# A change to a kernel

A Trainium2 kernel in raw Bass. Each change is traced through the code before it is run; then its result is given, and at the end why.

## The inputs

From the reference program:

~~~python
kernel_name = 'mk_sandwich_d1_jaxref_r8_f3b1ac'
~~~

The reference program's inputs, by name, type and shape:

~~~text
L0_attn_hidden_states: float32 [2, 512, 512]
L0_attn_in_proj_w: float32 [10304, 512]
L0_attn_conv_weight: float32 [6144, 4]
L0_attn_conv_bias: float32 [6144]
L0_attn_dt_bias: float32 [64]
L0_attn_A_log: float32 [64]
L0_attn_D: float32 [64]
L0_attn_norm_weight: float32 [4096]
L0_attn_out_proj_w: float32 [512, 4096]
L0_ffn_gate_q: int32 [1792, 512]
L0_ffn_gate_s: float32 [1792, 4]
L0_ffn_up_q: int32 [1792, 512]
L0_ffn_up_s: float32 [1792, 4]
L0_ffn_down_q: int32 [512, 1792]
L0_ffn_down_s: float32 [512, 14]
~~~

## The kernel

This version passes the check below. Parts that the changes do not touch are left out, as marked.

~~~python
from contextlib import ExitStack
import concourse.bass as bass
from concourse import mybir
F32 = mybir.dt.float32
F32R = mybir.dt.float32r
I32 = mybir.dt.int32
ALU = mybir.AluOpType
ACT = mybir.ActivationFunctionType
P = 128
DM = 512
NB, L = 2, 512
T = NB * L
NH, HD, NS = 64, 64, 128
NG = 8
HG = NH // NG
Q = 128
NC = L // Q
NT = T // Q
KT = DM // P
GW = HG * HD
CT = GW // P
NTILE = 2 + 2 * CT
NCONV = 2 + CT
TAPS = 4
NPAR = NCONV * (TAPS + 1) + 2 * CT
PD, PNW = NCONV * (TAPS + 1), NCONV * (TAPS + 1) + CT
# ... lines 27 to 29 left out
NU = NB * NG
DT, WE, CUM, DEC = range(4)
TILES = [(True, 0), (True, 1), (True, 2), (False, 0), (True, 3), (True, 4), (True, 5), (False, 1), (False, 2), (False, 3)]
# ... lines 33 to 38 left out
def tiles_in_part(p, rounds):
    return [r - p for r in rounds if 0 <= r - p < NT]
def tiles_up_to(n, conv):
    return sum(k == conv for k, _ in TILES[:n])
def last_user(n, same):
# ... lines 44 to 51 stand in the diff
        def sb(name, shape, dt, scope=ctx):
            return scope.enter_context(nc.sbuf_tensor(name, shape, dt))
        xT_hi = sb("xT_hi", [P, KT, T], F32R)
        xT_lo = sb("xT_lo", [P, KT, T], F32R)
        oacc = sb("oacc", [P, NT, DM], F32)
        con = sb("con", [P, 4, P], F32)
# ... lines 58 to 63 left out
        ident, tri, mask4, ones = (con[:, i, :] for i in range(4))
        mix = ExitStack()
        wo_raw = sb("wo_raw", [P, CT, DM], F32, mix)
        w_hi = sb("w_hi", [P, NTILE, KT, P], F32R, mix)
        w_lo = sb("w_lo", [P, NTILE, KT, P], F32R, mix)
        wo_hi = sb("wo_hi", [P, CT, DM], F32R, mix)
        wo_lo = sb("wo_lo", [P, CT, DM], F32R, mix)
        w_raw = sb("w_raw", [P, 2, KT * P], F32, mix)
        xc = sb("xc", [P, NB, NCONV, L], F32, mix)
        gate = sb("gate", [P, NB, CT, L], F32, mix)
        acc = sb("acc", [P, 2, L], F32, mix)
        th = sb("th", [P, L], F32, mix)
        cumb = sb("cumb", [P, 2, HG, Q], F32, mix)
        ecum = sb("ecum", [P, 2, CT, Q], F32, mix)
# ... lines 78 to 81 left out
        ybuf = sb("ybuf", [P, CT, Q], F32, mix)
        ysq = sb("ysq", [P, CT * Q], F32, mix)
        zbuf = sb("zbuf", [P, CT, Q], F32, mix)
        z_hi = sb("z_hi", [P, CT, Q], F32R, mix)
        z_lo = sb("z_lo", [P, CT, Q], F32R, mix)
        hst = sb("hst", [P, HG, HD], F32, mix)
        hdec = sb("hdec", [P, HG, HD], F32, mix)
        tab = sb("tab", [P, NU, 4, NC, HG], F32, mix)
        cur = sb("cur", [P, NB, 4, NC, HG], F32, mix)
        par = sb("par", [P, NG, NPAR], F32, mix)
        cpar = sb("cpar", [P, NB, NPAR], F32, mix)
        hp = sb("hp", [NH, 4], F32, mix)
# ... lines 94 to 96 left out
        xin = sb("xin", [P, 4, DM], F32, ffn)
        f_q = sb("f_q", [P, 2 * DM], I32, ffn)
        f_s = sb("f_s", [P, 2 * DM], F32, ffn)
        f_hi = sb("f_hi", [P, 2, 2 * DM], F32R, ffn)
        f_lo = sb("f_lo", [P, 2, 2 * DM], F32R, ffn)
        f_th = sb("f_th", [P, 2 * NB, L], F32, ffn)
        h_hi = sb("h_hi", [P, FT, T], F32R, ffn)
        h_lo = sb("h_lo", [P, FT, T], F32R, ffn)
        ffn.close()
        bank = [ctx.enter_context(nc.psum_tensor(f"bank{i}", [P, DM], F32)) for i in range(8)]
        B_OP, B_XT, B_S, B_YD, B_YO = bank[3:8]
# ... lines 108 to 113 stand in the diff
        s_scr = sem("s_scr")
        stats, aggr, var_eps, rstd = (sem(n) for n in ("stats", "aggr", "var_eps", "rstd"))
        const_set = sem("const_set")
        normed, xtp, xt_hi_done, xt_lo_done = (sem(n) for n in ("normed", "xtp", "xt_hi_done", "xt_lo_done"))
        wdt_split, dt_mm, pre_pe, pre_act, pre_dve = (
            sem(n) for n in ("wdt_split", "dt_mm", "pre_pe", "pre_act", "pre_dve"))
        ip_done, tap0, taps, th_done, xc_done = (sem(n) for n in ("ip_done", "tap0", "taps", "th_done", "xc_done"))
        tap_step, pre_step = sem("tap_step"), sem("pre_step")
        w_hi_done, w_lo_done, wo_hi_done, wo_lo_done = (
            sem(n) for n in ("w_hi_done", "w_lo_done", "wo_hi_done", "wo_lo_done"))
        cpar_done, cur_done = sem("cpar_done"), sem("cur_done")
        st_done, xt_done, yd_done, yo_done, dh_done, ssq_done, op_done = (
            sem(n) for n in ("st_done", "xt_done", "yd_done", "yo_done", "dh_done", "ssq_done", "op_done"))
        diff_done, e_done, sq_done, z_hi_done = sem("diff_done"), sem("e_done"), sem("sq_done"), sem("z_hi_done")
        sm_done, bt_done, xdt_done, m_done, yl_done, t1_done, y_done, h_done, z_lo_done = (
            sem(n) for n in ("sm_done", "bt_done", "xdt_done", "m_done", "yl_done", "t1_done", "y_done",
                             "h_done", "z_lo_done"))
        ms_done, oacc_done = sem("ms_done"), sem("oacc_done")
        dx_done, xw_done, hd_done, z_done, ysum_half, ysum, r_done = (
            sem(n) for n in ("dx_done", "xw_done", "hd_done", "z_done", "ysum_half", "ysum", "r_done"))
        s_xin = [sem(f"s_xin{i}") for i in range(4)]
        ln1, x2_done, x2n_done, x2tp = (sem(n) for n in ("ln1", "x2_done", "x2n_done", "x2tp"))
# ... lines 136 to 142 left out
        def wait(eng, s, n):
            if not isinstance(n, int) or n > 0:
                eng.wait_ge(s, n)
# ... lines 146 to 163 left out
        def steps(g):
            for b in range(NB):
                for c in range(NC):
                    more = not (b == NB - 1 and last_group(g))
                    yield b, c, g * NB + b, (g * NB + b) * NC + c, more, (g + b), 1 - b
        def wait_tile_read(eng, n, u):
            if TILES[n][0]:
                wait(eng, taps, u * NCONV + tiles_up_to(n + 1, True))
            else:
                wait(eng, xc_done, u * NTILE + n + 1)
# ... lines 174 to 180 left out
            else:
                eng.wait_ge(y_done, u * (NC - 1) + c)
        cumf = cumb[:].rearrange("p s h i -> p (s h i)")
        dt_raw, dt_abs = cumf[0:NH, 0:T], cumf[0:NH, T:2 * T]
        dt_e1 = ecum[:].rearrange("p s k i -> p (s k i)")[0:NH, :]
# ... lines 186 to 200 stand in the diff
                wait(sp, w_hi_done, g * NTILE + n - 1)
                wait(sp, w_lo_done, g * NTILE + n - 1)
                sp.dma_start(w_raw[:, n % 2, :], win[g, :, n, :]).then_inc(s_raw[n % 2], 16)
# ... lines 204 to 240 stand in the diff
                            if SPLIT_AT[n] == st + 1:
                                load_w(g + 1, n)
                        if st == 1:
                            load_wo(g + 1)
                    elif st == 1:
                        sp.wait_ge(wo_lo_done, NG * CT)
                        for t in range(4):
                            load_x(t)
                    elif st == NC:
                        sp.wait_ge(ip_done, NU * NTILE)
                        load_f(0)
            def load_x(t):
                wait(sp, x2tp, t - 3)
                sp.dma_start(xin[:, t % 4, :], x[t * P:(t + 1) * P, :]).then_inc(s_xin[t % 4], 16)
            def load_f(i):
                wait(sp, f_lo_done, i)
                sp.dma_start(f_q[:], gu_q[i]).then_inc(s_fq, 16)
                sp.dma_start(f_s[:], gu_s[i].unsqueeze(0).broadcast_to([P, 2 * DM])).then_inc(s_fs, 16)
            def load_down(i):
                wait(sp, f_lo_done, FT + max(i - 1, 0))
                w = half(i)
                sp.dma_start(f_q[:, w], dn_q[i]).then_inc(s_down[i % 2], 16)
                sp.dma_start(f_s[:, w], dn_s[i].unsqueeze(0).broadcast_to([P, DM])).then_inc(s_down[i % 2], 16)
            groups(sp, body)
            for t in range(4, NT):
                load_x(t)
            with sp.Fori(1, FT) as i:
                load_f(i)
            for i in range(FT):
                load_down(i)
            for t in range(NT):
                sp.wait_ge(y_out[t % 2], t // 2 + 1)
                sp.dma_start(out[t * P:(t + 1) * P, :], oacc[:, t, :]).then_inc(s_out, 16)
# ... lines 274 to 298 stand in the diff
                wait(pe, w_lo_done, g * NTILE + n + 1)
                m, back = last_user(n, BANKS)
                wait_tile_read(pe, m, u - back)
                s = slice(b * L, (b + 1) * L)
                for k in range(KT):
# ... lines 304 to 326 stand in the diff
                pe.wait_ge(ysum, q + 1)
                wait(pe, oacc_done, q)
                nc.tensor.matmul(B_OP[:, 0:1], ysq[:, 0:Q], ones[:, 0:1], start=True, stop=True).then_inc(ssq_done, 1)
            def out_project(g, q, changes):
                pe.wait_ge(z_hi_done, q + 1)
                pe.wait_ge(z_lo_done, q + 1)
                pe.wait_ge(wo_hi_done, (g + 1) * CT)
                pe.wait_ge(wo_lo_done, (g + 1) * CT)
                pe.wait_ge(h_done, changes)
                for k in range(CT):
                    last = split_product(B_OP[:], z_hi[:, k, :], z_lo[:, k, :], wo_hi[:, k, :], wo_lo[:, k, :],
                                         k == 0, k == CT - 1)
                last.then_inc(op_done, 1)
            def by_token(b, c, u, q):
                s = slice(c * Q, (c + 1) * Q)
                pe.wait_ge(xc_done, u * NTILE + ALL_CONV)
                wait(pe, sm_done, q)
                wait(pe, bt_done, q)
                nc.tensor.matmul(B_S[:, 0:Q], xc[:, b, 0, s], xc[:, b, 1, s], start=True, stop=True)
                nc.tensor.transpose(B_S[:, Q:2 * Q], xc[:, b, 0, s], ident).then_inc(st_done, 1)
                wait(pe, xdt_done, q)
                if more_x2 := tiles_in_part(3, [c + NC - 3] if isinstance(u, int) and u == NU - 1 else []):
                    pe.wait_ge(xt_lo_done, NT + more_x2[0] + 1)
                for k in range(CT):
                    last = nc.tensor.transpose(B_XT[:, k * P:(k + 1) * P], xc[:, b, 2 + k, s], ident)
                last.then_inc(xt_done, 1)
            by_token(0, 0, 0, 0)
            def body(g):
                for b, c, u, q, more, gn, bn in steps(g):
                    first = isinstance(q, int) and q == 0
# ... lines 357 to 361 left out
                    for h in range(HG):
                        last = nc.tensor.matmul(B_YD[(h % 2) * HD:(h % 2 + 1) * HD, (h // 2) * Q:(h // 2 + 1) * Q],
# ... lines 364 to 366 left out
                    if c > 0:
                        pe.wait_ge(h_done, nd)
                        wait(pe, t1_done, nd - 1)
                        for k in range(CT):
                            last = nc.tensor.matmul(B_YO[:, k * Q:(k + 1) * Q],
# ... lines 372 to 393 left out
            def transpose_x2(t, steps_used):
# ... lines 395 to 399 left out
                for k in range(KT):
                    last = nc.tensor.transpose(x2_bank(t)[:, k * P:(k + 1) * P], xin[:, t % 4, k * P:(k + 1) * P],
# ... lines 402 to 408 left out
            def pair(j):
                for r in range(2):
# ... lines 411 to 413 left out
                    for b in range(NB):
# ... lines 415 to 420 left out
                        for m, s_mm in ((0, g_mm), (1, u_mm)):
                            for k in range(KT):
                                w = slice(m * DM + k * P, m * DM + (k + 1) * P)
                                last = split_product(bank[4 * r + 2 * b + m][:], f_hi[:, r, w], f_lo[:, r, w],
# ... lines 425 to 431 left out
            def wait_down(i):
                pe.wait_ge(h_hi_done, (i + 1) * NB)
                pe.wait_ge(h_lo_done, (i + 1) * NB)
                pe.wait_ge(f_hi_done, FT + i + 1)
                pe.wait_ge(f_lo_done, FT + i + 1)
            for i in range(FT - 2):
                wait_down(i)
                for t in range(NT):
                    if i == 0 and t % 2 == 0:
                        pe.wait_ge(hbuf_done, (FT - 1) * NB + max(t // 2 - 1, 0))
                    last = down(i, t)
                last.then_inc(dn_mm, 1)
# ... lines 444 to 446 left out
                down(FT - 2, t)
                down(FT - 1, t).then_inc(dn_mm, 1)
        @block.scalar
        def _(act):
# ... lines 451 to 474 stand in the diff
                if conv:
                    act.wait_ge(cpar_done, u + 1)
                    m, back = last_user(n, ACC_SLOTS)
                    wait(act, xc_done, (u - back) * NTILE + m + 1)
                    p0 = k * (TAPS + 1)
                    nc.scalar.activation(acc[:, k % 2, :], bank[BANKS[n]][:], ACT.Identity,
                                         scale=cpar[:, b, p0 + TAPS - 1:p0 + TAPS], bias=cpar[:, b, p0 + TAPS:p0 + TAPS + 1]
                                         ).then_inc(tap0, 1)
                else:
                    wait(act, xc_done, u * NTILE + n)
                    nc.scalar.activation(th[:], bank[BANKS[n]][:], ACT.Tanh, scale=0.5).then_inc(th_done, 1)
            def second_pass(n, u):
                if TILES[n][0]:
# ... lines 488 to 510 stand in the diff
                for h in range(HG):
                    last = nc.scalar.activation(cumb[:, c % 2, h, :], cumb[:, c % 2, h, :], ACT.Relu, scale=-1.0,
                                                bias=cur[:, b, CUM, c, h:h + 1])
                last.then_inc(diff_done, 1)
                act.wait_ge(diff_done, q + 1)
                nc.scalar.activation(cumb[:, c % 2, :, :], cumb[:, c % 2, :, :], ACT.Exp, scale=-1.0).then_inc(e_done, 1)
            act.wait_ge(wdt_split, 2)
            act.wait_ge(dt_mm, NB)
            decays(0, 0, 0, 0)
            def body(g):
                for b, c, u, q, more, gn, bn in steps(g):
                    if nxt := following(b, c, u, more):
                        decays(*nxt, q + 1)
                    slot(SLOTS[c][0] if more else [], bn, u + 1)
                    wait_y(act, u, q, c)
                    wait(act, ssq_done, q)
                    nc.scalar.activation(ysq[:], ybuf[:].rearrange("p k i -> p (k i)"), ACT.Square).then_inc(sq_done, 1)
                    if not last_group(g):
                        for n in range(NTILE):
# ... lines 530 to 538 left out
                    if b == 0 and c == 0:
# ... lines 540 to 542 left out
                        for k in range(CT):
                            nc.scalar.activation(wo_hi[:, k, :], wo_raw[:, k, :], ACT.Copy,
                                                 scale=cpar[:, b, PNW + k:PNW + k + 1]).then_inc(wo_hi_done, 1)
# ... lines 546 to 565 left out
            def pair(j):
                for r in range(2):
# ... lines 568 to 572 left out
                    for b in range(NB):
                        act.wait_ge(g_mm, i * NB + b + 1)
                        wait(act, g_silu, (i - 1) * NB + b + 1)
                        nc.scalar.activation(f_th[:, b, :], bank[4 * r + 2 * b][:], ACT.Tanh, scale=0.5).then_inc(g_th, 1)
                    for b in range(NB):
                        act.wait_ge(hbuf_done, i * NB + b + 1)
                        nc.scalar.activation(h_hi[:, i, b * L:(b + 1) * L], f_th[:, 2 + b, :], ACT.Copy
# ... lines 580 to 583 left out
            for t in range(NT):
                act.wait_ge(shift_done, t + 1)
                wait(act, y_out[t % 2], t // 2)
                nc.scalar.activation(f_th[:, t % 2, :], bank[t][:], ACT.Identity, scale=ln_rs[:, 3 * NT + t:3 * NT + t + 1],
                                     bias=ln_sh[:, t:t + 1]).then_inc(fin_n, 1)
        @block.gpsimd
        def _(pool):
            nc.gpsimd.memset(mhalf[:], -0.5).then_inc(const_set, 1)
            pool.wait_ge(const_set, 1)
            def power(k):
                pool.wait_ge(var_eps, k + 1)
# ... lines 595 to 607 stand in the diff
                return cur[:, b, table, c, :].unsqueeze(2).broadcast_to([P, HG, HD])
            def skip_term(b, c, u, q):
                pool.wait_ge(xc_done, u * NTILE + ALL_CONV)
                pool.wait_ge(cpar_done, u + 1)
                wait(pool, sq_done, q)
                wait(pool, z_done, q)
                nc.gpsimd.tensor_tensor(ybuf[:], xc[:, b, 2:2 + CT, c * Q:(c + 1) * Q],
                                        cpar[:, b, PD:PD + CT].unsqueeze(2).broadcast_to([P, CT, Q]), ALU.mult
                                        ).then_inc(dx_done, 1)
            def state_terms(b, c, u, q):
                nd = u * (NC - 1) + c
                pool.wait_ge(cur_done, u + 1)
                if c < NC - 1:
                    pool.wait_ge(xdt_done, q + 1)
                    wait(pool, dh_done, nd)
                    nc.gpsimd.tensor_tensor(xw[:], xdt[:], over(WE, b, c), ALU.mult).then_inc(xw_done, 1)
                    if c > 0:
                        pool.wait_ge(h_done, nd)
                        nc.gpsimd.tensor_tensor(hdec[:], hst[:], over(DEC, b, c), ALU.mult).then_inc(hd_done, 1)
# ... lines 627 to 679 left out
            with pool.Fori(0, FT // 2 - 1) as j:
                for r in range(2):
                    split_f(j * 2 + r + 1, 1 - r, slice(0, 2 * DM))
            split_f(FT - 1, 1, slice(0, 2 * DM))
# ... lines 684 to 690 left out
        def _(dve):
            def moments(k, src):
                nc.vector.bn_stats(ln_st[:, k, :], src).then_inc(stats, 1)
                dve.wait_ge(stats, k + 1)
                nc.vector.bn_aggr(ln_mv[:, k, :], ln_st[:, k, :]).then_inc(aggr, 1)
                dve.wait_ge(aggr, k + 1)
                nc.vector.tensor_scalar(ln_ve[:, k:k + 1], ln_mv[:, k, 1:2], EPS, None, ALU.add).then_inc(var_eps, 1)
# ... lines 698 to 709 stand in the diff
                    dve.wait_ge(dx_done, q0)
                    dve.wait_ge(e_done, q0)
                    dve.wait_ge(xw_done, (u - 1) * (NC - 1))
                    dve.wait_ge(hd_done, (u - 1) * (NC - 2))
                    if b == 0:
                        dve.wait_ge(wo_hi_done, g * CT)
                if not (isinstance(u, int) and u == 0):
# ... lines 717 to 727 stand in the diff
                    done = u * NCONV + tiles_up_to(n, True)
                    dve.wait_ge(tap0, done + 1)
                    dve.wait_ge(cpar_done, u + 1)
                    p0 = k * (TAPS + 1)
                    for d in range(1, TAPS):
                        last = nc.vector.scalar_tensor_tensor(
                            out=acc[:, k % 2, d:L], in0=bank[BANKS[n]][:, 0:L - d],
                            scalar=cpar[:, b, p0 + TAPS - 1 - d:p0 + TAPS - d], in1=acc[:, k % 2, d:L],
                            op0=ALU.mult, op1=ALU.add)
                        if d < TAPS - 1:
                            last.then_inc(tap_step, 1)
                            dve.wait_ge(tap_step, done * (TAPS - 2) + d)
                    last.then_inc(taps, 1)
                else:
                    dve.wait_ge(th_done, u * NTILE + n + 1)
                    wait(dve, z_done, (u - 1) * NC)
                    nc.vector.scalar_tensor_tensor(out=gate[:, b, k, :], in0=th[:], scalar=1.0,
                                                   in1=bank[BANKS[n]][:], op0=ALU.add, op1=ALU.mult).then_inc(xc_done, 1)
            def second_use(n, b, u):
                conv, k = TILES[n]
                if conv:
                    dve.wait_ge(th_done, u * NTILE + n + 1)
                    wait(dve, dx_done, (u - 1) * NC)
                    wait(dve, yd_done, (u - 1) * NC)
                    wait(dve, yo_done, (u - 1) * (NC - 1))
                    nc.vector.scalar_tensor_tensor(out=xc[:, b, k, :], in0=th[:], scalar=1.0, in1=acc[:, k % 2, :],
                                                   op0=ALU.add, op1=ALU.mult).then_inc(xc_done, 1)
            def slot(tiles, b, u, before_last=None):
                for n in tiles:
                    if n > 0:
                        second_use(n - 1, b, u)
                    if before_last and n == tiles[-1]:
                        before_last()
                    first_use(n, b, u)
            dve.wait_ge(s_par, 16)
            nc.vector.tensor_scalar(par[:, :, PD:PD + 2 * CT], par[:, :, PD:PD + 2 * CT], 0.5, None, ALU.mult
                                    ).then_inc(pre_dve, 1)
            dve.wait_ge(pre_dve, 1)
            nc.vector.tensor_copy(cpar[:, 0, :], par[:, 0, :]).then_inc(cpar_done, 1)
# ... lines 767 to 782 stand in the diff
            nc.vector.tensor_scalar(hp[:, 3:4], hp[:, 2:3], -1.0, None, ALU.mult).then_inc(pre_dve, 1)
            dve.wait_ge(pre_step, 3)
            dve.wait_ge(pre_dve, 4)
            nc.vector.scalar_tensor_tensor(out=dt_h, in0=dt_raw, scalar=0.0, in1=dt_ln, op0=ALU.max, op1=ALU.add
                                           ).then_inc(pre_dve, 1)
            dve.wait_ge(pre_dve, 5)
            nc.vector.tensor_scalar(a_h, dt_h, hp[:, 3:4], None, ALU.mult).then_inc(pre_dve, 1)
            def by_unit(table, b):
# ... lines 791 to 823 stand in the diff
            slot(range(5, NTILE), 0, 0)
            dve.wait_ge(pre_step, 4)
            def mean_square(q):
                dve.wait_ge(ssq_done, q + 1)
                wait(dve, r_done, q)
                nc.vector.tensor_scalar(rms[:, 0:1], B_OP[:, 0:1], 1.0 / GW, EPS, ALU.mult, ALU.add
                                        ).then_inc(ms_done, 1)
            def gather_out(g, t, q):
                dve.wait_ge(op_done, q + 1)
                dve.wait_ge(r_done, q + 1)
                if isinstance(g, int) and g == 0:
                    nc.vector.tensor_scalar(oacc[:, t, :], B_OP[:], rms[:, 1:2], None, ALU.mult).then_inc(oacc_done, 1)
                else:
                    nc.vector.scalar_tensor_tensor(out=oacc[:, t, :], in0=B_OP[:], scalar=rms[:, 1:2], in1=oacc[:, t, :],
                                                   op0=ALU.mult, op1=ALU.add).then_inc(oacc_done, 1)
            def matrix(b, c, u, q):
# ... lines 840 to 842 left out
                nc.vector.tensor_tensor(smask[:], B_S[:, 0:Q], mask4, ALU.mult).then_inc(sm_done, 1)
                nc.vector.tensor_copy(btok[:], B_S[:, Q:2 * Q]).then_inc(bt_done, 1)
# ... lines 845 to 856 left out
            def body(g):
                for b, c, u, q, more, gn, bn in steps(g):
                    first = isinstance(q, int) and q == 0
# ... lines 860 to 864 left out
                    if c > 0:
                        dve.wait_ge(yo_done, nd)
                        dve.wait_ge(s_ecum[c % 2], ecum_loads(u, c) * 32)
                        nc.vector.tensor_tensor(ecum[:, c % 2, :, :], B_YO[:].rearrange("p (k i) -> p k i", k=CT),
                                                ecum[:, c % 2, :, :], ALU.mult).then_inc(t1_done, 1)
                        dve.wait_ge(yl_done, q + 1)
                        dve.wait_ge(t1_done, nd)
                        nc.vector.tensor_tensor(ybuf[:], ybuf[:], ecum[:, c % 2, :, :], ALU.add).then_inc(y_done, 1)
                    if c < NC - 1:
# ... lines 874 to 878 left out
                        else:
                            dve.wait_ge(hd_done, u * (NC - 2) + c)
                            nc.vector.tensor_tensor(hflat, B_OP[:], hdec[:].rearrange("p h d -> p (h d)"), ALU.add
                                                    ).then_inc(h_done, 1)
                    if nxt := following(b, c, u, more):
                        matrix(*nxt, q + 1)
                    if c == 0 and more:
                        copy_params(gn, bn, u + 1)
                    slot(SLOTS[c][0] if more else [], bn, u + 1)
                    if last_group(g):
                        for p in (3, 2, 1):
                            for t in tiles_in_part(p, [b * NC + c - 1]):
                                x2_part(p, t)
                    if not first:
                        gather_out(g if b or c else g - 1, (b * NC + c - 1) % NT, q - 1)
# ... lines 894 to 896 left out
                    if more:
                        slot(SLOTS[c][1], bn, u + 1, lambda: mean_square(q))
# ... lines 899 to 902 left out
                    if b == 0 and c == 0:
                        for k in range(CT):
                            dve.wait_ge(wo_hi_done, g * CT + k + 1)
                            nc.vector.scalar_tensor_tensor(out=wo_lo[:, k, :], in0=wo_raw[:, k, :],
                                                           scalar=cpar[:, b, PNW + k:PNW + k + 1],
                                                           in1=wo_hi[:, k, :].bitcast(F32), op0=ALU.mult,
                                                           op1=ALU.subtract).then_inc(wo_lo_done, 1)
            def x2_part(p, t):
# ... lines 911 to 923 left out
                else:
                    dve.wait_ge(xt_hi_done, NT + t + 1)
                    sl = slice(t * P, (t + 1) * P)
# ... lines 927 to 984 left out
def lay_out(a):
# ... lines 986 to 994 left out
    win = np.stack([(conv_tiles if conv else gate_tiles)[:, :, k] for conv, k in TILES], axis=2)
    wdt = np.zeros((P, KT, P), np.float32)
# ... lines 997 to 1008 left out
    tri = (i[:, None] <= i[None, :]).astype(np.float32)
    consts = np.stack([np.eye(P, dtype=np.float32), tri, tri * np.float32(0.25), np.ones((P, P), np.float32)], axis=1)
# ... lines 1011 to 1039 left out
~~~

## The check

Each version is built for the chip and then run in the instruction-level simulator with its race detector on. The run must end, and the outputs must be finite and agree with the reference within bounds. A version can fail by a data race, a semaphore race, a deadlock, NaN or inf, wrong values, a read of memory that it has not written, or a refusal by the build. The simulator fills memory that was never written with NaN and refuses most reads of bytes that still belong to an earlier tile.

## Change 1, to the kernel above

~~~diff
--- before.py
+++ after.py
@@ -44,8 +44,10 @@
     back = [m for m in range(n) if same[m] == same[n]]
     return (back[-1], 0) if back else (max(m for m in range(NTILE) if same[m] == same[n]), 1)
 def mixer_and_ffn(nc, x, win, wdt, wo, parg, hpar, consts, gu_q, gu_s, dn_q, dn_s, out):
-    cum_dram = nc.dram_tensor("cum_dram", [NG, NT, HG * Q], F32, kind="Internal").ap()
-    ecum_dram = nc.dram_tensor("ecum_dram", [NG, NT, 2, CT * Q], F32, kind="Internal").ap()
+    cum_dram = nc.dram_tensor("cum_dram", [NH, T], F32, kind="Internal").ap()
+    ecum_dram = nc.dram_tensor("ecum_dram", [NH, T], F32, kind="Internal").ap()
+    cum_rows = cum_dram.rearrange("(g h) (t i) -> g t h i", g=NG, t=NT)
+    ecum_rows = ecum_dram.rearrange("(g k s) (t i) -> g t s k i", g=NG, k=CT, t=NT)
     with ExitStack() as ctx:
         def sem(name):
             return ctx.enter_context(nc.semaphore(name))
@@ -108,6 +110,7 @@
         s_x = [sem(f"s_x{t}") for t in range(NT)]
         s_con, s_par, s_hp, s_wdt = (sem(n) for n in ("s_con", "s_par", "s_hp", "s_wdt"))
         s_raw = [sem(f"s_raw{i}") for i in range(2)]
+        s_first = [sem(f"s_first{n}") for n in range(2, NTILE)]
         s_woraw = sem("s_woraw")
         s_cumb = [sem(f"s_cumb{i}") for i in range(2)]
         s_ecum = [sem(f"s_ecum{i}") for i in range(2)]
@@ -186,15 +189,18 @@
         dt_ln = xc[:, 1, 0:2, :].rearrange("p k i -> p (k i)")[0:NH, :]
         wdt_raw = xc[:, 1, 2, :].rearrange("p (k i) -> p k i", k=KT)
         dt_h, a_h, cum_h, ecum_h = dt_e1, dt_abs, dt_raw, dt_ln
+        first_raw = ([w_raw[:, n, :] for n in range(2)] + [gate[:, 1, k, :] for k in range(CT)]
+                     + [xc[:, 1, k, :] for k in range(3, NCONV)] + [ybuf[:].rearrange("p k i -> p (k i)")])
         a_tok, cum_tok = (v[:].rearrange("p h d -> p (h d)") for v in (xdt, xw))
         diff_tok, w_tok = ysq[:], zbuf[:].rearrange("p k i -> p (k i)")
         block = ctx.enter_context(nc.Block())
         @block.sync
         def _(sp):
-            for t in range(NT):
+            for t in range(4):
                 sp.dma_start(oacc[:, t, :], x[t * P:(t + 1) * P, :]).then_inc(s_x[t], 16)
-            sp.dma_start(con[:], consts).then_inc(s_con, 16)
-            sp.dma_start(wdt_raw, wdt).then_inc(s_wdt, 16)
+                if t == 1:
+                    sp.dma_start(con[:], consts).then_inc(s_con, 16)
+                    sp.dma_start(wdt_raw, wdt).then_inc(s_wdt, 16)
             sp.dma_start(hp[:, 0:2], hpar).then_inc(s_hp, 16)
             sp.dma_start(par[:], parg).then_inc(s_par, 16)
             def load_w(g, n):
@@ -204,37 +210,41 @@
             def load_wo(g):
                 wait(sp, wo_lo_done, g * CT)
                 sp.dma_start(wo_raw[:], wo[g]).then_inc(s_woraw, 16)
-            def load_chunk(g, b, c, u, q):
+            def load_cum(g, b, c, u, q):
                 t = b * NC + c
                 wait(sp, yd_done, q - 1)
-                sp.dma_start(cumb[:, c % 2, :, :].rearrange("p h i -> p (h i)"),
-                             cum_dram[g, t, :].unsqueeze(0).broadcast_to([P, HG * Q])).then_inc(s_cumb[c % 2], 16)
+                sp.dma_start(cumb[:, c % 2, :, :], cum_rows[g, t].unsqueeze(0).broadcast_to([P, HG, Q])
+                             ).then_inc(s_cumb[c % 2], 16)
+            def load_ecum(g, b, c, u):
+                t = b * NC + c
                 if c > 0:
                     wait(sp, y_done, u * (NC - 1) + (0, 0, -1, 1)[c])
                     for par_ in range(2):
-                        sp.dma_start(ecum[par_ * HD:(par_ + 1) * HD, c % 2, :, :].rearrange("p h i -> p (h i)"),
-                                     ecum_dram[g, t, par_, :].unsqueeze(0).broadcast_to([HD, CT * Q])
+                        sp.dma_start(ecum[par_ * HD:(par_ + 1) * HD, c % 2, :, :],
+                                     ecum_rows[g, t, par_].unsqueeze(0).broadcast_to([HD, CT, Q])
                                      ).then_inc(s_ecum[c % 2], 16)
             for n in range(NTILE):
-                load_w(0, n)
+                sp.dma_start(first_raw[n], win[0, :, n, :]).then_inc(s_raw[n] if n < 2 else s_first[n - 2], 16)
+                if n < 4:
+                    sp.dma_start(oacc[:, n + 4, :], x[(n + 4) * P:(n + 5) * P, :]).then_inc(s_x[n + 4], 16)
             load_wo(0)
+            sp.wait_ge(pre_dve, 11)
+            sp.dma_start(cum_dram, cum_h).then_inc(s_scr, 16)
+            sp.wait_ge(s_scr, 16)
+            load_cum(0, 0, 0, 0, 0)
+            load_cum(0, 0, 1, 0, 1)
             sp.wait_ge(pre_dve, 15)
-            for g in range(NG):
-                sp.dma_start(cum_dram[g].rearrange("t (h i) -> h t i", h=HG),
-                             cum_h[g * HG:(g + 1) * HG, :].rearrange("h (t i) -> h t i", t=NT)).then_inc(s_scr, 16)
-                for hh in range(2):
-                    sp.dma_start(ecum_dram[g, :, hh, :].rearrange("t (h i) -> h t i", h=CT),
-                                 ecum_h[g * HG + hh:(g + 1) * HG:2, :].rearrange("h (t i) -> h t i", t=NT)
-                                 ).then_inc(s_scr, 16)
-            sp.wait_ge(s_scr, 16 * 3 * NG)
-            load_chunk(0, 0, 0, 0, 0)
-            load_chunk(0, 0, 1, 0, 1)
+            sp.dma_start(ecum_dram, ecum_h).then_inc(s_scr, 16)
+            sp.wait_ge(s_scr, 32)
+            load_ecum(0, 0, 1, 0)
             def body(g):
                 for b, c, u, q, more, gn, bn in steps(g):
                     if c < NC - 2:
-                        load_chunk(g, b, c + 2, u, q + 2)
+                        load_cum(g, b, c + 2, u, q + 2)
+                        load_ecum(g, b, c + 2, u)
                     elif more:
-                        load_chunk(gn, bn, c + 2 - NC, u + 1, q + 2)
+                        load_cum(gn, bn, c + 2 - NC, u + 1, q + 2)
+                        load_ecum(gn, bn, c + 2 - NC, u + 1)
                     st = b * NC + c
                     if not last_group(g):
                         for n in range(NTILE):
@@ -274,25 +284,10 @@
             sp.wait_ge(s_out, 16 * NT)
         @block.tensor
         def _(pe):
-            pe.wait_ge(s_con, 16)
-            for t in range(NT):
-                pe.wait_ge(normed, t + 1)
-                wait(pe, xt_lo_done, t - 1)
-                for k in range(KT):
-                    last = nc.tensor.transpose(bank[t % 2][:, k * P:(k + 1) * P], oacc[:, t, k * P:(k + 1) * P], ident)
-                last.then_inc(xtp, 1)
             def split_product(o, l_hi, l_lo, r_hi, r_lo, first, final):
                 nc.tensor.matmul(o, l_hi, r_hi, start=first, stop=False)
                 nc.tensor.matmul(o, l_hi, r_lo, start=False, stop=False)
                 return nc.tensor.matmul(o, l_lo, r_hi, start=False, stop=final)
-            pe.wait_ge(wdt_split, 2)
-            pe.wait_ge(xt_lo_done, NT)
-            for b in range(NB):
-                s = slice(b * L, (b + 1) * L)
-                for k in range(KT):
-                    last = split_product(bank[2 + b][:], z_hi[:, k, :], z_lo[:, k, :], xT_hi[:, k, s], xT_lo[:, k, s],
-                                         k == 0, k == KT - 1)
-                last.then_inc(dt_mm, 1)
             def project(g, b, n, u):
                 k0 = u * NTILE + n
                 wait(pe, w_hi_done, g * NTILE + n + 1)
@@ -304,23 +299,47 @@
                     last = split_product(bank[BANKS[n]][:], w_hi[:, n, k, :], w_lo[:, n, k, :],
                                          xT_hi[:, k, s], xT_lo[:, k, s], k == 0, k == KT - 1)
                 last.then_inc(ip_done, 1)
-            for n in range(2):
-                project(0, 0, n, 0)
-            pe.wait_ge(pre_dve, 6)
-            for src, o in ((dt_h, bank[4]), (a_h, bank[5])):
+            def transpose_x(t):
+                pe.wait_ge(normed, t + 1)
+                wait(pe, xt_lo_done, t - 3)
+                for k in range(KT):
+                    last = nc.tensor.transpose(bank[4 + t % 4][:, k * P:(k + 1) * P], oacc[:, t, k * P:(k + 1) * P], ident)
+                last.then_inc(xtp, 1)
+            def dt_product(b):
+                pe.wait_ge(xt_lo_done, (b + 1) * NC)
+                s = slice(b * L, (b + 1) * L)
+                for k in range(KT):
+                    last = split_product(bank[3 + b][:], z_hi[:, k, :], z_lo[:, k, :], xT_hi[:, k, s], xT_lo[:, k, s],
+                                         k == 0, k == KT - 1)
+                last.then_inc(dt_mm, 1)
+            pe.wait_ge(s_con, 16)
+            for t in range(NC + 1):
+                transpose_x(t)
+            pe.wait_ge(wdt_split, 2)
+            dt_product(0)
+            transpose_x(NC + 1)
+            project(0, 0, 0, 0)
+            transpose_x(NC + 2)
+            transpose_x(NC + 3)
+            project(0, 0, 1, 0)
+            dt_product(1)
+            project(0, 0, 2, 0)
+            def by_tokens(src, o):
                 for t in range(NT):
                     last = nc.tensor.transpose(o[:, t * NH:(t + 1) * NH], src[:, t * P:(t + 1) * P], ident[0:NH, 0:NH])
                 last.then_inc(pre_pe, 1)
-            project(0, 0, 2, 0)
+            pe.wait_ge(pre_dve, 6)
+            by_tokens(a_h, bank[6])
+            pe.wait_ge(pre_dve, 7)
+            nc.tensor.matmul(bank[7][:], tri, a_tok, start=True, stop=True).then_inc(pre_pe, 1)
+            nc.tensor.matmul(bank[4][:], ones, a_tok, start=True, stop=True).then_inc(pre_pe, 1)
+            project(0, 0, 3, 0)
             pe.wait_ge(pre_dve, 8)
-            nc.tensor.matmul(bank[6][:], tri, a_tok, start=True, stop=True).then_inc(pre_pe, 1)
-            nc.tensor.matmul(bank[7][:], ones, a_tok, start=True, stop=True).then_inc(pre_pe, 1)
-            project(0, 0, 3, 0)
-            pe.wait_ge(pre_dve, 9)
             for t in range(NT):
-                last = nc.tensor.transpose(bank[4 + t // 4][0:NH, (t % 4) * P:(t % 4 + 1) * P],
+                last = nc.tensor.transpose(bank[5 + t // 4][0:NH, (t % 4) * P:(t % 4 + 1) * P],
                                            cum_tok[:, t * NH:(t + 1) * NH], ident)
             last.then_inc(pre_pe, 1)
+            by_tokens(dt_h, bank[3])
             for n in range(4, NTILE):
                 project(0, 0, n, 0)
             def sum_squares(q):
@@ -451,24 +470,22 @@
             act.wait_ge(s_wdt, 16)
             nc.scalar.activation(z_hi[:], wdt_raw, ACT.Copy).then_inc(wdt_split, 1)
             def split_w(g, n):
-                act.wait_ge(s_raw[n % 2], (g * (NTILE // 2) + n // 2 + 1) * 16)
+                if isinstance(g, int) and g == 0:
+                    act.wait_ge(s_raw[n] if n < 2 else s_first[n - 2], 16)
+                    src = first_raw[n]
+                else:
+                    act.wait_ge(s_raw[n % 2], ((g - 1) * (NTILE // 2) + n // 2 + 2) * 16)
+                    src = w_raw[:, n % 2, :]
                 wait(act, ip_done, ((g - 1) * NB + 1) * NTILE + n + 1)
-                nc.scalar.activation(w_hi[:, n, :, :].rearrange("p k c -> p (k c)"), w_raw[:, n % 2, :], ACT.Copy
-                                     ).then_inc(w_hi_done, 1)
+                nc.scalar.activation(w_hi[:, n, :, :].rearrange("p k c -> p (k c)"), src, ACT.Copy).then_inc(w_hi_done, 1)
+            act.wait_ge(s_hp, 16)
+            nc.scalar.activation(hp[:, 2:3], hp[:, 1:2], ACT.Exp).then_inc(pre_act, 1)
             for t in range(NT):
                 act.wait_ge(xtp, t + 1)
-                nc.scalar.activation(xT_hi[:, :, t * P:(t + 1) * P], bank[t % 2][:].rearrange("p (k i) -> p k i", k=KT),
+                nc.scalar.activation(xT_hi[:, :, t * P:(t + 1) * P], bank[4 + t % 4][:].rearrange("p (k i) -> p k i", k=KT),
                                      ACT.Copy).then_inc(xt_hi_done, 1)
-            for n in range(2):
-                split_w(0, n)
-            act.wait_ge(s_hp, 16)
-            nc.scalar.activation(hp[:, 2:3], hp[:, 1:2], ACT.Exp).then_inc(pre_act, 1)
-            act.wait_ge(pre_dve, 2)
-            nc.scalar.activation(dt_abs, dt_abs, ACT.Exp, scale=-1.0).then_inc(pre_act, 1)
-            act.wait_ge(pre_dve, 3)
-            nc.scalar.activation(dt_ln, dt_e1, ACT.Ln).then_inc(pre_act, 1)
-            for n in range(2, NTILE):
-                split_w(0, n)
+                if t > 2:
+                    split_w(0, t - 3)
             def first_pass(n, b, u):
                 conv, k = TILES[n]
                 act.wait_ge(ip_done, u * NTILE + n + 1)
@@ -488,23 +505,30 @@
                     act.wait_ge(taps, u * NCONV + tiles_up_to(n + 1, True))
                     wait(act, xc_done, u * NTILE + n)
                     nc.scalar.activation(th[:], acc[:, TILES[n][1] % 2, :], ACT.Tanh, scale=0.5).then_inc(th_done, 1)
+            first_pass(0, 0, 0)
+            act.wait_ge(pre_dve, 2)
+            nc.scalar.activation(dt_abs, dt_abs, ACT.Exp, scale=-1.0).then_inc(pre_act, 1)
+            first_pass(1, 0, 0)
+            act.wait_ge(pre_dve, 3)
+            nc.scalar.activation(dt_ln, dt_e1, ACT.Ln).then_inc(pre_act, 1)
+            for n in range(NT - 3, NTILE):
+                split_w(0, n)
+            second_pass(0, 0)
             def slot(tiles, b, u):
                 for n in tiles:
                     if n > 0:
                         second_pass(n - 1, u)
                     first_pass(n, b, u)
-            slot(range(4), 0, 0)
-            act.wait_ge(pre_pe, 4)
-            act.wait_ge(pre_dve, 10)
+            slot([2, 3], 0, 0)
+            act.wait_ge(pre_dve, 9)
             nc.scalar.activation(w_tok, diff_tok, ACT.Exp).then_inc(pre_act, 1)
             for b in range(NB):
                 o = tab[:, b::NB, DEC, :, :].rearrange("p g c h -> p c g h")
-                i_ = bank[7][:, b * (DM // 2):(b + 1) * (DM // 2)].rearrange("p (c g h) -> p c g h", c=NC, h=HG)
+                i_ = bank[4][:, b * (DM // 2):(b + 1) * (DM // 2)].rearrange("p (c g h) -> p c g h", c=NC, h=HG)
                 nc.scalar.activation(o, i_, ACT.Exp).then_inc(pre_act, 1)
-            slot([4], 0, 0)
-            act.wait_ge(pre_dve, 13)
+            act.wait_ge(pre_dve, 11)
             nc.scalar.activation(ecum_h, cum_h, ACT.Exp).then_inc(pre_act, 1)
-            slot(range(5, NTILE), 0, 0)
+            slot(range(4, NTILE), 0, 0)
             def decays(b, c, u, q):
                 act.wait_ge(s_cumb[c % 2], cumb_loads(u, c) * 16)
                 act.wait_ge(cur_done, u + 1)
@@ -595,13 +619,15 @@
                 nc.gpsimd.tensor_tensor(ln_rs[:, k:k + 1], ln_ve[:, k:k + 1], mhalf[:], ALU.pow).then_inc(rstd, 1)
             def split_w(g, n):
                 pool.wait_ge(w_hi_done, g * NTILE + n + 1)
-                nc.gpsimd.tensor_tensor(w_lo[:, n, :, :].rearrange("p k c -> p (k c)"), w_raw[:, n % 2, :],
+                src = first_raw[n] if isinstance(g, int) and g == 0 else w_raw[:, n % 2, :]
+                nc.gpsimd.tensor_tensor(w_lo[:, n, :, :].rearrange("p k c -> p (k c)"), src,
                                         w_hi[:, n, :, :].rearrange("p k c -> p (k c)").bitcast(F32), ALU.subtract
                                         ).then_inc(w_lo_done, 1)
             for t in range(NT):
                 power(t)
-            pool.wait_ge(wdt_split, 1)
-            nc.gpsimd.tensor_tensor(z_lo[:], wdt_raw, z_hi[:].bitcast(F32), ALU.subtract).then_inc(wdt_split, 1)
+                if t == 1:
+                    pool.wait_ge(wdt_split, 1)
+                    nc.gpsimd.tensor_tensor(z_lo[:], wdt_raw, z_hi[:].bitcast(F32), ALU.subtract).then_inc(wdt_split, 1)
             for n in range(NTILE):
                 split_w(0, n)
             def over(table, b, c):
@@ -698,12 +724,17 @@
             def normalize(k, dst, src):
                 dve.wait_ge(rstd, k + 1)
                 return nc.vector.tensor_scalar(dst, src, ln_mv[:, k, 0:1], ln_rs[:, k:k + 1], ALU.subtract, ALU.mult)
-            for t in range(NT + 1):
+            for t in range(NT + 3):
                 if t < NT:
                     dve.wait_ge(s_x[t], 16)
                     moments(t, oacc[:, t, :])
-                if t > 0:
+                if 0 < t <= NT:
                     normalize(t - 1, oacc[:, t - 1, :], oacc[:, t - 1, :]).then_inc(normed, 1)
+                if t > 2:
+                    dve.wait_ge(xt_hi_done, t - 2)
+                    sl = slice((t - 3) * P, (t - 2) * P)
+                    nc.vector.tensor_tensor(xT_lo[:, :, sl], bank[4 + (t - 3) % 4][:].rearrange("p (k i) -> p k i", k=KT),
+                                            xT_hi[:, :, sl].bitcast(F32), ALU.subtract).then_inc(xt_lo_done, 1)
             def copy_params(g, b, u):
                 if not (isinstance(u, int) and u < 2):
                     q0 = (u - 1) * NC
@@ -717,11 +748,6 @@
                     nc.vector.tensor_copy(cpar[:, b, :], par[:, g, :]).then_inc(cpar_done, 1)
                 nc.vector.tensor_copy(cur[:, b, :, :, :].rearrange("p k c h -> p (k c h)"),
                                       tab[:, u, :, :, :].rearrange("p k c h -> p (k c h)")).then_inc(cur_done, 1)
-            for t in range(NT):
-                dve.wait_ge(xt_hi_done, t + 1)
-                sl = slice(t * P, (t + 1) * P)
-                nc.vector.tensor_tensor(xT_lo[:, :, sl], bank[t % 2][:].rearrange("p (k i) -> p k i", k=KT),
-                                        xT_hi[:, :, sl].bitcast(F32), ALU.subtract).then_inc(xt_lo_done, 1)
             def first_use(n, b, u):
                 conv, k = TILES[n]
                 if conv:
@@ -767,16 +793,18 @@
             dve.wait_ge(s_hp, 16)
             dve.wait_ge(dt_mm, NB)
             for b in range(NB):
-                last = nc.vector.tensor_scalar(dt_raw[:, b * L:(b + 1) * L], bank[2 + b][0:NH, :], hp[:, 0:1], None, ALU.add)
+                last = nc.vector.tensor_scalar(dt_raw[:, b * L:(b + 1) * L], bank[3 + b][0:NH, :], hp[:, 0:1], None, ALU.add)
             last.then_inc(pre_step, 1)
             dve.wait_ge(pre_step, 1)
             nc.vector.scalar_tensor_tensor(out=dt_abs, in0=dt_raw, scalar=-1.0, in1=dt_raw, op0=ALU.mult, op1=ALU.max
                                            ).then_inc(pre_dve, 1)
+            first_use(0, 0, 0)
             dve.wait_ge(pre_act, 2)
             nc.vector.tensor_scalar(dt_e1, dt_abs, 1.0, None, ALU.add).then_inc(pre_dve, 1)
             dve.wait_ge(pre_dve, 3)
             nc.vector.scalar_tensor_tensor(out=dt_abs, in0=dt_e1, scalar=-1.0, in1=dt_abs, op0=ALU.add, op1=ALU.subtract
                                            ).then_inc(pre_step, 1)
+            first_use(1, 0, 0)
             dve.wait_ge(pre_step, 2)
             dve.wait_ge(pre_act, 3)
             nc.vector.tensor_tensor(dt_ln, dt_ln, dt_abs, ALU.subtract).then_inc(pre_step, 1)
@@ -791,33 +819,33 @@
                 return tab[:, b::NB, table, :, :].rearrange("p g c h -> p c g h")
             def by_token(flat, b):
                 return flat[:, b * (DM // 2):(b + 1) * (DM // 2)].rearrange("p (c g h) -> p c g h", c=NC, h=HG)
-            slot([0], 0, 0)
+            second_use(0, 0, 0)
             dve.wait_ge(pre_pe, 1)
-            for b in range(NB):
-                last = nc.vector.tensor_scalar(by_unit(DT, b), by_token(bank[4][:], b), 0.5, None, ALU.mult)
-            last.then_inc(pre_dve, 1)
+            nc.vector.tensor_copy(a_tok, bank[6][:]).then_inc(pre_dve, 1)
+            slot([2], 0, 0)
             dve.wait_ge(pre_pe, 2)
-            nc.vector.tensor_copy(a_tok, bank[5][:]).then_inc(pre_dve, 1)
-            slot([1], 0, 0)
+            nc.vector.tensor_copy(cum_tok, bank[7][:]).then_inc(pre_dve, 1)
             dve.wait_ge(pre_pe, 3)
-            nc.vector.tensor_copy(cum_tok, bank[6][:]).then_inc(pre_dve, 1)
+            dve.wait_ge(pre_dve, 8)
+            nc.vector.tensor_tensor(diff_tok, bank[4][:], cum_tok, ALU.subtract).then_inc(pre_dve, 1)
+            slot([3], 0, 0)
             dve.wait_ge(pre_pe, 4)
-            dve.wait_ge(pre_dve, 9)
-            nc.vector.tensor_tensor(diff_tok, bank[7][:], cum_tok, ALU.subtract).then_inc(pre_dve, 1)
+            for k in range(2):
+                nc.vector.tensor_copy(cum_h[:, k * 4 * P:(k + 1) * 4 * P], bank[5 + k][0:NH, :]).then_inc(pre_dve, 1)
             for b in range(NB):
                 last = nc.vector.tensor_copy(by_unit(CUM, b), by_token(cum_tok, b))
             last.then_inc(pre_dve, 1)
-            slot([2, 3], 0, 0)
             dve.wait_ge(pre_pe, 5)
-            for k in range(2):
-                nc.vector.tensor_copy(cum_h[:, k * 4 * P:(k + 1) * 4 * P], bank[4 + k][0:NH, :]).then_inc(pre_dve, 1)
+            for b in range(NB):
+                last = nc.vector.tensor_scalar(by_unit(DT, b), by_token(bank[3][:], b), 0.5, None, ALU.mult)
+            last.then_inc(pre_dve, 1)
             dve.wait_ge(pre_act, 4)
             for b in range(NB):
                 last = nc.vector.tensor_scalar(by_unit(WE, b), by_token(w_tok, b), 0.5, None, ALU.mult)
             last.then_inc(pre_dve, 1)
-            slot([4], 0, 0)
             dve.wait_ge(pre_act, 7)
             nc.vector.tensor_scalar(ecum_h, ecum_h, 0.5, None, ALU.mult).then_inc(pre_dve, 1)
+            slot([4], 0, 0)
             dve.wait_ge(pre_dve, 15)
             copy_params(0, 0, 0)
             nc.vector.memset(oacc[:, NT - 1, :], 0.0).then_inc(pre_step, 1)
~~~

### Trace

1. The hunks in order.
- DRAM scratch becomes `[NH, T]`, with views `cum_rows` and `ecum_rows`.
- New semaphores `s_first[0..7]`; new aliases `first_raw` over `w_raw`, `gate[:,1]`, `xc[:,1,3:6]` and `ybuf`.
- SP: x, constant and first-weight loads are reordered. `load_chunk` splits into `load_cum` and `load_ecum`. The scratch store of cum moves to `pre_dve` 11, and the store of ecum stays at 15.
- PE: x transposes rotate over banks 4..7. dt products go to banks 3 and 4, `a_h` to bank 6, the sums to 7 and 4, cum rows to 5 and 6, and `dt_h` to bank 3.
- ACT: `split_w` sources, interleaving with the transposes, and new `pre_dve` counts 9 and 11.
- Pool: the `split_w` source; the `z_lo` split moves to t == 1.
- DVE: `xT_lo` is merged into the layer-norm loop, `first_use` calls move, and the `pre_dve` order changes.

2. Scratch layout. `(g k s)` puts head g*8 + 2k + s at `[g,t,s,k]`, matching the old `hh` stride of 2. `cum_rows[g,t]` is `[8,128]`, broadcast to `[128,8,128]`, which is the shape of a `cumb` slot. The layout is consistent.

3. Does `first_raw` have ten entries of the right size? 2 + CT(4) + 3 + 1 = 10 = NTILE, each 512 fp32. `wdt_raw` is `xc[:,1,2]` and `dt_ln` is `xc[:,1,0:2]`, so neither is touched. Unit 1 writes `gate[:,1]` and `xc[:,1]` only after its projections, and PE has passed `w_lo_done` 10 in `project(0,0,9)` by then. `ybuf` is first written by Pool's `skip_term`, later on the queue that ran `split_w(0,9)`. Pool's own read is covered by its `xdt_done` 1 wait in `state_terms`, behind PE's `w_lo_done` 10, and ACT's read precedes through `w_hi_done` 10.

4. Raw load counts: group 0 gives `s_raw[0]` and `s_raw[1]` 16 each. For g=1, n=0 ACT waits (0+0+2)*16 = 32, the second load on it; for g=1, n=8 it waits 96, the sixth. Correct.

5. Transposes: t=4 reuses bank 4 and waits `xt_lo_done` 1; t=7 waits 4. DVE's lo read follows `xt_hi_done`, so both readers of the old tile are done. Can the merged loop lock? PE's `transpose_x(4)` needs `normed` 5, given in DVE trip 5, which needs `xt_hi_done` 3. `dt_product(0)` needs `xt_lo_done` 4, given in trip 6 with `xt_hi_done` 4. `project(0,0,0)` needs `w_lo_done` 1, so Pool must finish `power(7)`, needing `moments(7)` in trip 7; that sits before that trip's `xt_hi_done` 5 wait, and five transposes are already issued. `wdt_split` 2 comes after `power(1)`. No cycle.

6. Bank reuse after that. `dt_product(1)` writes bank 4 after `xt_lo_done` 8. Bank 6 takes `a_h` after the same wait. The `ones` product into bank 4 waits `pre_dve` 7, after DVE's read of the dt product, which `pre_step` 1 closes. Bank 6 is rewritten after `pre_dve` 8, past the `a_tok` copy at 7. Bank 3 takes `dt_h` after that same early read. ACT's DEC read of bank 4 waits `pre_dve` 9, which is DVE's `diff_tok` read.

7. Count `pre_dve` on DVE: 1 par, 2 `dt_abs`, 3 `dt_e1`, 4 `hp[:,3:4]`, 5 `dt_h`, 6 `a_h`, 7 `a_tok`, 8 `cum_tok`, 9 `diff_tok`, 10 and 11 the two `cum_h` halves, 12 CUM, 13 DT, 14 WE, 15 `ecum_h` scaling. `pre_act`: 1 hp, 2 Exp, 3 Ln, 4 `w_tok`, 5 and 6 DEC, 7 `ecum_h`. The waits on both sides match, and ACT's `slot([2, 3])` pairs with DVE's `slot([2])` and `slot([3])`. `BANKS` is left out, so its exact indices stay open.

8. What did the old `sp.wait_ge(pre_dve, 15)` cover that the new 11 does not? `cum_h` is `dt_raw`, which is `cumf[0:NH, 0:T]`. `cumf` flattens `cumb`, and one slot has HG*Q = 1024 = T elements. So `cum_h` is exactly slot 0 of `cumb` on partitions 0..63. `a_h` = `dt_abs` is slot 1.

9. New SP order: `wait_ge(pre_dve, 11)`, store of `cum_h` to `cum_dram`, `wait_ge(s_scr, 16)`, then `load_cum(0, 0, 0, 0, 0)`. The last writes `cumb[:, 0, :, :]`, all 128 partitions. Its only inner wait is `wait(sp, yd_done, q - 1)`, with q-1 = -1, so none is emitted. Slot 1's `load_cum(0,0,1,0,1)` has q-1 = 0, also none.

10. Who still reads slot 0? ACT: `act.wait_ge(pre_dve, 11)` then `activation(ecum_h, cum_h, ACT.Exp)`, incrementing `pre_act` to 7. Both SP and ACT are released by the same value 11. SP never waits for `pre_act` 7 before the load; `s_scr` 16 says only that the store DMA landed. DVE waits `pre_act` 7 before increment 15, so the old wait for 15 covered ACT's read, but SP now takes it after the two loads. Could the DMA round trips be an order? They are elapsed time, not an increment SP observes. ACT also has the w_tok Exp and two DEC Exps ahead of this one. DVE's CUM table copy reads `cum_tok` in `xw`, so it is unaffected.

11. Does slot 1 suffer too? `a_h` is read by PE before `pre_pe` 1, then DVE makes 7. SP at 11 is past that, so slot 1 is clean. The ecum side: `load_ecum(0,0,1,0)` writes slot 1 of `ecum`, over part of `dt_e1`, after 15. PE's read of `dt_h` ended at `pre_pe` 5, before 13. Clean.

12. Weighing. The startup has no deadlock in the printed lines, and the new banks and staging buffers are closed by named waits. The one fault is DMA write `load_cum(0,0,0,0,0)` against ACT's read of `cum_h`, the same bytes with no ordering edge on any schedule. In elapsed time the read may well finish first, leaving the values right, but the race detector should report the missing edge. The forecast is a data race on `cumb` slot 0 during the startup.

Verdict before the run: it fails with a data race (chance of passing: 5 in 100).

### Result

The version failed with a data race.

~~~text
RaceCondition: Single-core race (core 0)
WRITE(cumb) without proper synchronization with prior op READ(cumb) which is Activation instruction #33, but this WRITE is only synchronized with Activation instructions through #29. The current op is SDMA packets on HWDGE queue of SP (qSPDynamicHW) engines 0,1,2,3,4,5,6,7,8,9,10,11,12,13,14,15 (#24 on engine 0).
Prior Instruction I-3691 : ACT Activation wait:S[pre_dve]>=11 out=[dt.float32@xc_set+3072:[[6144, 64], [1, 1024]]] in=[dt.float32@cumb_set:[[2048, 64], [1, 1024]], 0, 1, 0] func=ActivationFunctionType.Exp  update:S[pre_act]++1
Current Instruction I-78 :  SP DMACopy wait:S[s_scr]>=16 out=[dt.float32@cumb_set:[[2048, 128], [128, 8], [1, 128]]] in=[dt.float32@cum_dram_set:[[0, 128], [1024, 8], [1, 128]]] queue=qSPDynamicHW mode=Copy oob_is_err=True cce_op=AluOpType.bypass single_packet=False ant_dge_precooked=True  update:S[s_cumb0]+=16
~~~

## Trying a fix

Step 10 found it: DMACopy I-78 writes `cumb` after `s_scr` 16 while Activation #33 (I-3691) may still read it; SP must observe `pre_act` 7. The same lost cover affects `ecum_h`: its store may still read `xc` when DVE starts unit 1, so DVE needs `s_scr` 32.

~~~diff
--- before.py
+++ after.py
@@ -232,4 +232,5 @@
             sp.dma_start(cum_dram, cum_h).then_inc(s_scr, 16)
             sp.wait_ge(s_scr, 16)
+            sp.wait_ge(pre_act, 7)
             load_cum(0, 0, 0, 0, 0)
             load_cum(0, 0, 1, 0, 1)
@@ -852,4 +853,5 @@
             slot(range(5, NTILE), 0, 0)
             dve.wait_ge(pre_step, 4)
+            dve.wait_ge(s_scr, 32)
             def mean_square(q):
                 dve.wait_ge(ssq_done, q + 1)
~~~

`pre_act` reaches 7 exactly at the `ecum_h` Exp, which needs nothing that SP issues after the new wait. `s_scr` reaches 32 after the `ecum_h` store, which needs only `pre_dve` 15, earlier on DVE's queue. So neither wait closes a cycle, and both counts are final values. The second wait orders the `xc` read before the unit 1 writes. What remains is a fault in left-out lines, such as bank indices or `SLOTS`; a pass is likely. Chance of passing: 87 in 100.

The patched version passed the check.

The pass confirms that the reported race is gone; it does not prove hunk 2, which no run tested alone (nor was the patched version run on a chip). Both waits order real accesses, so the patch cures. "needs only `pre_dve` 15" is false: the store also queues behind `pre_act` 7 and `s_scr` 16. Hunk 2 holds back all later DVE work, unit 0's first step included; the wait could stand before unit 1's first `slot`.

## Why change 1 failed

The deciding rule comes from the code and message: a write issued by another engine must be ordered after the read of the bytes that it overwrites, and two waiters on one value are not ordered by that value. In the passing kernel, DVE took `pre_act` 7 before increment 15, which covered ACT's read.

Hunk 2 closes another gap, likely and not run alone. The `ecum_h` store reads `xc[:, 1, 0:2]`, while unit 1's `second_use` writes there. At c = 0 no printed wait puts DVE after `s_scr` 32; from c = 1, `s_ecum[1]` does. Whether a write falls at c = 0 rests on `SLOTS`, which is left out. Formerly even the first cum load followed every scratch store.

The Trainium skill's architecture page calls unsynchronised concurrent access a real hazard. A late Exp on a chip would read the broadcast rows of group 0's eight heads in place of each partition's own head, so harm is possible; that timing is not run.

The trace in hindsight. The forecast was right. Steps 8 to 10 decided it.

Step 5 is false at "given in DVE trip 5, which needs `xt_hi_done` 3": `normalize(4)` precedes that wait in trip 5, so `normed` 5 needs only trip 4's `xt_hi_done` 2. The no-cycle finding stands.

Step 12 is likely false at "The one fault": at c = 0 no printed wait orders unit 1's DVE writes to `xc[:, 1, 0:2]` after the `ecum_h` store's read. This rests on the left-out `SLOTS`. Steps 3 and 11 checked the staging reads and the `ecum` buffer but not this source. The runs do not settle that gap, since the first stopped at the `cumb` race and the patched version closes both together.

To carry over. When one late wait before scratch stores and reloads is split into earlier ones, list every reader of the aliased bytes, the outgoing DMA included, and find the wait that each later writer now makes on it.
